# A change to a kernel

A Trainium2 kernel in raw Bass. Each change is traced through the code before it is run; then its result is given, and at the end why.

## The inputs

The reference program's inputs, by name, type and shape:

~~~text
x: float32 [6250, 128]
src: int32 [106250]
dst: int32 [106250]
edge_attr_64: float32 [106250, 64]
edge_type_4: int32 [106250]
L0_gnn_W_rel: float32 [4, 128, 128]
L0_gnn_att_src_rel: float32 [4, 8, 16]
L0_gnn_att_dst_rel: float32 [4, 8, 16]
L0_gnn_bias_rel: float32 [4, 128]
L0_gnn_W_self: float32 [128, 128]
L0_gnn_W_cross: float32 [128, 128]
L0_gnn_att_src_lang: float32 [8, 16]
L0_gnn_att_dst_lang: float32 [8, 16]
L0_gnn_bias_lang: float32 [128]
L1_gnn_We1: float32 [320, 256]
L1_gnn_We2: float32 [256, 128]
L1_gnn_Wn1: float32 [256, 256]
L1_gnn_Wn2: float32 [256, 128]
~~~

## The kernel

This version passes the check below. Parts that the changes do not touch are left out, as marked.

~~~python
import concourse.bass as bass
from concourse import mybir
from contextlib import ExitStack
F32, I32, BF16 = mybir.dt.float32, mybir.dt.int32, mybir.dt.bfloat16
ALU = mybir.AluOpType
ACT = mybir.ActivationFunctionType
AX = mybir.AxisListType
ds = bass.ds
P = 128
N_NODES, N_EDGES = 6250, 106250
C = 128
R, H, D = 4, 8, 16
EF = 64
HID = 256
XR = C + H
TILES = 50
NP = TILES * P
WIN = 64
WINDOWS = -(-N_NODES // WIN)
WSLOTS = NP // WIN
G = 8
STEPS = -(-((N_EDGES + (P - 1) * WINDOWS) // P) // (2 * G)) * (2 * G)
DCOLS = -(-N_EDGES // P)
# ... lines 24 to 31 left out
def flat(ap):
    return ap.rearrange("p a b -> p (a b)")
class Links:
    def __init__(self, eng, sem, start=0):
        self.eng, self.sem, self.n, self.start = eng, sem, 0, start
    def mark(self, ins):
        ins.then_inc(self.sem, 1)
        self.n += 1
# ... lines 40 to 44 left out
def pipeline(eng, groups, ring, stages):
    depth = max(skew for skew, _ in stages)
    head = -(-(depth + ring) // ring) * ring
    assert groups % ring == 0 and groups > head
    def tick(t, h):
        for skew, f in stages:
            if not isinstance(t, int) or 0 <= t - skew < groups:
                f(t - skew, (h - skew) % ring)
    for t in range(head):
        tick(t, t % ring)
    with eng.Fori(head // ring, groups // ring) as i:
        for h in range(ring):
            tick(i * ring + h, h)
    for t in range(groups, groups + depth):
        tick(t, t % ring)
def past(j, n):
    return not isinstance(j, int) or j >= n
def filled(j, slot, ring, inc):
    return (j // ring + 1) * inc if isinstance(j, int) else (j - slot) * (inc // ring) + inc
class Chain:
    def __init__(self, eng, sem, per):
        self.eng, self.sem, self.per, self.n, self.j = eng, sem, per, 0, 0
    def group(self, j):
        assert self.n in (0, self.per), self.n
        self.j, self.n = j, 0
    def mark(self, ins):
        ins.then_inc(self.sem, 1)
        self.n += 1
    def link(self, ins):
        self.mark(ins)
        self.eng.wait_ge(self.sem, self.j * self.per + self.n)
def settle(eng, K):
    eng.sem_inc(K.passed, 1)
def registers(nc, eng, engine, table, k, n, top):
    return nc.values_load_multi_w_load_instructions(table[0:1, ds(k, n)], engines=(engine,), min_val=0, max_val=top)[1]
class Phase:
# ... lines 81 to 87 left out
    def sb(self, name, shape, dt=F32):
        return self.ctx.enter_context(self.nc.sbuf_tensor(f"{self.name}_{name}", shape, dt))
    def ps(self, name, shape):
        n = 1
        for x in shape[1:]:
            n *= x
        t = self.ctx.enter_context(self.nc.psum_tensor(f"{self.name}_{name}", [shape[0], -(-n // 512) * 512], F32))
        if len(shape) == 2:
            return t[:, 0:n]
        dims = dict(zip("bcd", shape[2:]))
        names = " ".join("abcd"[:len(shape) - 1])
        return t[:, 0:n].rearrange(f"p ({names}) -> p {names}", **dims)
# ... lines 100 to 133 left out
def schedule(nc, K, T):
    with Phase(nc, "sched") as ph:
        dst = ph.sb("dst", [P, DCOLS], I32)
        win_i = ph.sb("win_i", [P, DCOLS], I32)
        win = ph.sb("win", [P, DCOLS], BF16)
        junk = ph.sb("junk", [P, DCOLS], BF16)
        below = ph.sb("below", [P, WINDOWS + 1])
        off = ph.sb("off", [P, WINDOWS + 1])
        count = ph.sb("count", [P, WINDOWS], I32)
# ... lines 143 to 154 left out
        s_dst, s_v, s_pe, s_t, s_back = (ph.sem(x) for x in ("dst", "v", "pe", "t", "back"))
# ... lines 156 to 158 left out
        def _(sp):
            sp.dma_start(dst[:, :], T.dst).then_inc(s_dst, 16)
# ... lines 161 to 165 left out
            sp.dma_start(K.reg_w[:, :], T.sched_w.rearrange("(a s) -> a s", a=1)).then_inc(s_back, 16)
            sp.dma_start(K.reg_e[:, :], T.sched_e.rearrange("(a s) -> a s", a=1)).then_inc(s_back, 16)
            sp.dma_start(K.wstep_i[:, :], T.sched_w.rearrange("(a s) -> a s", a=1)[:, 0:STEPS]
                         .to_broadcast([P, STEPS])).then_inc(s_back, 16)
            sp.wait_ge(s_back, 48)
        @block.tensor
        def _(pe):
            pe.wait_ge(s_cnt, WINDOWS + 1)
            pe.matmul(off_ps[:, :], K.ones[:, :], below[:, :], start=True, stop=True).then_inc(s_pe, 1)
        @block.vector
        def _(dve):
# ... lines 177 to 180 left out
            with dve.Fori(0, WINDOWS + 1) as w:
                dve.tensor_scalar(junk[:, :], win[:, :], K.ramp[:, ds(w, 1)], 0.0, ALU.is_lt, ALU.add,
                                  accum_out=below[:, ds(w, 1)]).then_inc(s_cnt, 1)
# ... lines 184 to 208 left out
def node_inputs(nc, K, T):
    with Phase(nc, "node") as ph:
# ... lines 211 to 226 left out
        rows = ph.sb("rows", [P, 2, R, XR])
# ... lines 228 to 232 left out
        s_w, s_x, s_v, s_adiag, s_fold, s_stat, s_var, s_sd, s_norm = (
# ... lines 234 to 238 left out
        def _(sp):
            sp.dma_start(x[:, :, :], T.x.rearrange("(t p) c -> p t c", p=P)).then_inc(s_x, 16)
# ... lines 241 to 245 left out
            def store(t, b):
                sp.wait_ge(s_rel, t + 1)
                sp.wait_ge(s_small, t + 1)
                sp.dma_start(T.xrel.rearrange("(r n) c -> n r c", r=R)[ds(t * P, P), :, :],
                             rows[:, b, :, :]).then_inc(s_st[b], 16)
                sp.dma_start(T.esrc.rearrange("(r n) c -> n r c", r=R)[ds(t * P, P), :, :],
                             rows[:, b, :, C:XR]).then_inc(s_st[b], 16)
# ... lines 253 to 257 left out
        def _(dve):
            L = Links(dve, s_v)
            dve.wait_ge(s_w, 80)
            dve.tensor_tensor(adiag[:, :, :], att[:, :].unsqueeze(2).to_broadcast([P, NA, H]),
                              K.headmask[:, :].unsqueeze(1).to_broadcast([P, NA, H]), ALU.mult).then_inc(s_adiag, 1)
# ... lines 263 to 267 left out
            dve.wait_ge(s_x, 16)
# ... lines 269 to 278 left out
            dve.sem_inc(s_var, 1)
            dve.wait_ge(s_sd, 1)
            L.link(dve.reciprocal(rstd[:, :], rstd[:, :]))
            dve.scalar_tensor_tensor(nmr[:, :], mean[:, :], -1.0, rstd[:, :], ALU.mult, ALU.mult).then_inc(s_norm, 1)
# ... lines 283 to 295 left out
        def _(act):
# ... lines 297 to 304 left out
            def evacuate(t, b):
# ... lines 306 to 308 left out
                act.activation(rows[:, b, :, 0:C], x_ps[b][:, :, :], ACT.Copy).then_inc(s_rel, 1)
            pipeline(act, TILES, 2, [(0, normalize), (1, evacuate)])
        @block.tensor
        def _(pe):
# ... lines 313 to 320 left out
            def transpose(t, b):
                pe.wait_ge(s_h, t + 1)
                if past(t, 2):
                    pe.wait_ge(s_hTs, t - 1)
                pe.transpose(hT_ps[b][:, :], h[:, b, :], K.ident[:, :]).then_inc(s_hT, 1)
            def products(t, b):
# ... lines 327 to 332 left out
                for q in range(2):
                    last = pe.matmul(e_ps[b][:, q, :], hT[:, b, q * WIN:(q + 1) * WIN], flat(w_ed[:, :, :]),
                                     start=True, stop=True)
                last.then_inc(s_prod, 1)
            pipeline(pe, TILES, 2, [(0, transpose), (0, products)])
def relation_maxima(nc, K, T):
    with Phase(nc, "max") as ph:
        GROUPS = STEPS // G
        rec = ph.sb("rec", [P, 2, G, REC], I32)
        idx = ph.sb("idx", [P, 2, G], I32)
# ... lines 343 to 354 left out
        onehot = ph.sb("onehot", [P, 2, G, WIN])
        maxima = ph.sb("maxima", [WIN, WSLOTS, R * H + 1])
        mm = ph.sb("mm", [WIN, WSLOTS, R, H])
        both = ph.sb("both", [WIN, WSLOTS, R, 2, H])
# ... lines 359 to 366 left out
        s_pc, s_prep, s_mc, s_m, s_tr, s_mt, s_scan, s_bk, s_rt, s_oh, s_node, s_acc = (
# ... lines 368 to 371 left out
        def _(sp):
# ... lines 373 to 382 left out
            sp.dma_start(T.valid.rearrange("(w n) r -> n w r", n=WIN), valid[:, :, :]).then_inc(s_out, 16)
            sp.wait_ge(s_out, 32)
        @block.gpsimd
        def _(pool):
            def gather(j, b):
                pool.wait_ge(s_prep, j + 1)
                if past(j, 2):
                    pool.wait_ge(s_m, j - 1)
                settle(pool, K)
                for u in range(G):
                    pool.indirect_dma_start(es[:, b, u, :], None, T.esrc,
                                            bass.IndirectOffsetOnAxis(ap=idx[:, b, u:u + 1], axis=0)).then_inc(s_es[b], 16)
            pipeline(pool, GROUPS, 2, [(0, gather)])
        @block.vector
        def _(dve):
# ... lines 398 to 402 left out
            def prepare(j, b):
                k = j * G
                src, dst, typ, prev, nxt = (rec[:, b, :, c] for c in range(5))
                dve.wait_ge(s_rec[b], filled(j, b, 2, 16 * G))
# ... lines 407 to 421 left out
            def separate(j, b):
                dve.wait_ge(s_es[b], filled(j, b, 2, 16 * G))
                dve.wait_ge(s_prep, j + 1)
                if past(j, 2):
                    dve.wait_ge(s_tr, j - 1)
# ... lines 427 to 434 left out
                dve.tensor_tensor(onehot[:, b, :, :], K.ramp[:, 0:WIN].unsqueeze(1).to_broadcast([P, G, WIN]),
                                  lastloc[:, b, :].unsqueeze(2).to_broadcast([P, G, WIN]), ALU.is_equal).then_inc(s_oh, 1)
            def scan(j, b):
# ... lines 438 to 442 left out
                first = isinstance(j, int) and j == 0
# ... lines 444 to 446 left out
            def keep(j, b):
                dve.wait_ge(s_node, j + 1)
                w = registers(nc, dve, mybir.EngineType.DVE, K.reg_w, j * G, G, WINDOWS - 1)
                for u in range(G):
                    if u or past(j, 1):
                        dve.wait_ge(s_acc, j * G + u)
                    dst = maxima[:, ds(w[u], 1), :].rearrange("n a c -> n (a c)")
                    dve.tensor_tensor(dst, dst, node_ps[b][:, u, :], ALU.add).then_inc(s_acc, 1)
            pipeline(dve, GROUPS, 2, [(4, keep), (3, scan), (2, separate), (0, prepare)])
            L = Links(dve, s_end)
            dve.wait_ge(s_acc, STEPS)
# ... lines 458 to 469 left out
            dve.sem_inc(s_fin, 1)
        @block.scalar
        def _(act):
            def move(j, b):
                act.wait_ge(s_tr, j + 1)
                if past(j, 2):
                    act.wait_ge(s_scan, j - 1)
                act.activation(mT[:, b, :], mT_ps[:, :], ACT.Copy).then_inc(s_mt, 1)
            def move_back(j, b):
# ... lines 479 to 481 left out
                act.activation(runT[:, b, :, 0:R * H], runT_ps[:, :, :], ACT.Copy).then_inc(s_rt, 1)
# ... lines 483 to 485 left out
        def _(pe):
            def transpose(j, b):
                pe.wait_ge(s_m, j + 1)
                if past(j, 1):
                    pe.wait_ge(s_mt, j)
                    pe.wait_ge(s_scan, j)
                settle(pe, K)
                for u in range(G):
                    pe.transpose(mT_ps[:, u * P:(u + 1) * P], m[:, b, u, :], K.ident[:, :])
                for u in range(G):
                    last = pe.matmul(beg_ps[:, u * P:(u + 1) * P], beg[:, b, u:u + 1].to_broadcast([P, R * H]),
                                     K.identb[:, :], start=True, stop=True)
                last.then_inc(s_tr, 1)
            def back(j, b):
# ... lines 500 to 503 left out
                for u in range(G):
                    last = pe.transpose(runT_ps[:, u, :], run[:, b, u * P:(u + 1) * P], K.ident[0:R * H, 0:R * H])
                last.then_inc(s_bk, 1)
            def by_node(j, b):
                pe.wait_ge(s_rt, j + 1)
                pe.wait_ge(s_oh, j + 1)
                if past(j, 2):
                    pe.wait_ge(s_acc, (j - 1) * G)
                for u in range(G):
                    last = pe.matmul(node_ps[b][:, u, :], onehot[:, b, u, :], runT[:, b, u, :], start=True, stop=True)
                last.then_inc(s_node, 1)
            pe.wait_ge(s_init, 2)
            pipeline(pe, GROUPS, 2, [(2, by_node), (1, back), (0, transpose)])
def relation_attention(nc, K, T, acc):
    with Phase(nc, "att") as ph:
        U, RG = 4, 4
        GROUPS = STEPS // U
        S2 = 2 * H
        idx = ph.sb("idx", [P, RG, U], I32)
        xg = ph.sb("xg", [P, RG, U, XR])
        onehot = ph.sb("onehot", [P, RG, U, WIN])
# ... lines 525 to 540 left out
        s_idx, s_oh, s_tr, s_oT, s_dst, s_sc, s_sel, s_p, s_pc, s_px, s_kh, s_sum, s_acc = (
            ph.sem(n) for n in ("idx", "oh", "tr", "oT", "dst", "sc", "sel", "p", "pc", "px", "kh", "sum", "acc"))
        block = ph.block()
        @block.sync
        def _(sp):
            def load(j, b):
# ... lines 547 to 550 left out
                for u in range(U):
                    sp.dma_start(edw[:, b, u, :], T.edm[ds(w[u] * WIN, WIN), :]).then_inc(s_ed[b], 16)
            pipeline(sp, GROUPS, RG, [(0, load)])
        @block.gpsimd
        def _(pool):
            def gather(j, b):
                pool.wait_ge(s_idx, j + 1)
                if past(j, RG):
                    pool.wait_ge(s_px, j - RG + 1)
                settle(pool, K)
                for u in range(U):
                    pool.indirect_dma_start(xg[:, b, u, :], None, T.xrel,
                                            bass.IndirectOffsetOnAxis(ap=idx[:, b, u:u + 1], axis=0)).then_inc(s_xg[b], 16)
            pipeline(pool, GROUPS, RG, [(0, gather)])
        @block.vector
        def _(dve):
            dve.memset(acc[:, :, :, :], 0.0).then_inc(s_acc, 1)
            dve.wait_ge(s_acc, 1)
            sc, pc = Chain(dve, s_sc, 4), Chain(dve, s_pc, 1)
            def indices(j, b):
                dve.tensor_copy(idx[:, b, :], K.idx[:, ds(j * U, U)]).then_inc(s_idx, 1)
            def hots(j, b):
                if past(j, RG):
                    dve.wait_ge(s_tr, j - RG + 1)
                dve.tensor_tensor(mask[:, b, :, :], K.ramp[:, 0:R].unsqueeze(1).to_broadcast([P, U, R]),
                                  K.typ[:, ds(j * U, U)].unsqueeze(2).to_broadcast([P, U, R]), ALU.is_equal)
                dve.tensor_tensor(onehot[:, b, :, :], K.ramp[:, 0:WIN].unsqueeze(1).to_broadcast([P, U, WIN]),
                                  K.loc[:, ds(j * U, U)].unsqueeze(2).to_broadcast([P, U, WIN]), ALU.is_equal).then_inc(s_oh, 1)
            def keyhots(j, b):
                if past(j, 2):
                    dve.wait_ge(s_sum, (j - 1) * U)
                for u in range(U):
                    last = dve.tensor_scalar(keyhot[:, b % 2, u, :], K.ramp[:, :], K.key[:, ds(j * U + u, 1)], None, ALU.is_equal)
                last.then_inc(s_kh, 1)
            def select(j, b):
                dve.wait_ge(s_dst, j + 1)
                dve.wait_ge(s_oh, j + 1)
# ... lines 588 to 591 left out
                dve.wait_ge(s_xg[b], filled(j, b, RG, 16 * U))
# ... lines 593 to 597 left out
            def weigh(j, b):
                dve.wait_ge(s_p, j + 1)
                if past(j, RG):
                    dve.wait_ge(s_sum, (j - RG + 1) * U)
                pc.group(j)
                pc.link(dve.tensor_scalar(px[:, b, :, C:XR], p[:, b, :, :], 1.0, None, ALU.min))
                dve.tensor_tensor(px[:, b, :, 0:C].rearrange("p u (h d) -> p u h d", h=H),
                                  xg[:, b, :, 0:C].rearrange("p u (h d) -> p u h d", h=H),
                                  px[:, b, :, C:XR].unsqueeze(3).to_broadcast([P, U, H, D]), ALU.mult).then_inc(s_px, 1)
            def add(j, b):
                w = registers(nc, dve, mybir.EngineType.DVE, K.reg_w, j * U, U, WINDOWS - 1)
                for u in range(U):
                    dve.wait_ge(s_sum, j * U + u + 1)
                    dve.wait_ge(s_acc, j * U + u + 1)
                    dst = acc[:, ds(w[u], 1), :, :].rearrange("n a b c -> n (a b c)")
                    dve.tensor_tensor(dst, dst, flat(sum_ps[u][:, :, :]), ALU.add).then_inc(s_acc, 1)
            pipeline(dve, GROUPS, RG, [(4, add), (3, weigh), (2, select), (2, keyhots), (1, hots), (0, indices)])
            dve.wait_ge(s_acc, STEPS + 1)
        @block.scalar
        def _(act):
            def move(j, b):
                act.wait_ge(s_tr, j + 1)
                if past(j, RG):
                    act.wait_ge(s_dst, j - RG + 1)
                act.activation(onehotT[:, b, :], oT_ps[0][:, :], ACT.Copy).then_inc(s_oT, 1)
# ... lines 623 to 629 left out
        def _(pe):
            def transpose(j, b):
                pe.wait_ge(s_oh, j + 1)
                if past(j, 1):
                    pe.wait_ge(s_oT, j)
                settle(pe, K)
                for u in range(U):
                    last = pe.transpose(oT_ps[0][:, u * P:(u + 1) * P], onehot[:, b, u, :], K.ident[:, :])
                last.then_inc(s_tr, 1)
            def expand(j, b):
                pe.wait_ge(s_oT, j + 1)
                pe.wait_ge(s_ed[b], filled(j, b, RG, 16 * U))
                if past(j, 2):
                    pe.wait_ge(s_sel, j - 1)
                for u in range(U):
                    last = pe.matmul(dst_ps[b % 2][:, u, :], onehotT[:, b, u * P:(u + 1) * P], edw[:, b, u, :],
                                     start=True, stop=True)
                last.then_inc(s_dst, 1)
            def sums(j, b):
                pe.wait_ge(s_kh, j + 1)
                pe.wait_ge(s_px, j + 1)
                for u in range(U):
                    if past(j, 1):
                        pe.wait_ge(s_acc, (j - 1) * U + u + 2)
                    for q in range(2):
                        last = pe.matmul(sum_ps[u][:, q, :], keyhot[:, b % 2, u, q * P:(q + 1) * P], px[:, b, u, :],
                                         start=True, stop=True)
                    last.then_inc(s_sum, 1)
            pipeline(pe, GROUPS, RG, [(2, sums), (0, transpose), (0, expand)])
def node_update(nc, K, T, acc):
# ... lines 660 to 696 left out
    with Phase(nc, "mix") as ph:
        M = R + 1
        CR = C + H
# ... lines 700 to 739 left out
        def _(sp):
# ... lines 741 to 755 left out
            for tab in T.sums:
                rows = tab.rearrange("(a p f) c -> a p (f c)", p=P, f=4)
                for a in range(rows.shape[0]):
                    sp.dma_start(rows[a, :, :], zero[:, :]).then_inc(s_zd, 16)
            sp.wait_ge(s_zd, 16 * 2 * rows.shape[0])
# ... lines 761 to 763 left out
        def _(dve):
            dve.wait_ge(s_w, 80)
            dve.tensor_scalar(adiag[:, :], K.headmask[:, :], att[:, 2 * R:2 * R + 1], None, ALU.mult).then_inc(s_adiag, 1)
            dve.tensor_scalar(hide[:, :, :], valid[:, :, :], 1.0, BIG, ALU.subtract, ALU.mult).then_inc(s_adiag, 1)
# ... lines 768 to 771 left out
            def logits(t, b):
                dve.wait_ge(s_ent, t + 1)
                dve.wait_ge(s_in[b], filled(t, b, 2, 32))
# ... lines 775 to 785 left out
            def mix(t, b):
# ... lines 787 to 790 left out
                e.link(dve.tensor_tensor(ex[:, b, :, :], ex[:, b, :, :], den[:, :].unsqueeze(1).to_broadcast([P, M, H]), ALU.mult))
                e.link(dve.tensor_tensor(prod[:, :, :].rearrange("p m (h d) -> p (m h) d", h=H),
                                         ent[:, b, :, :].rearrange("p m (h d) -> p (m h) d", h=H),
                                         flat(ex[:, b, :, :]).unsqueeze(2).to_broadcast([P, M * H, D]), ALU.mult))
# ... lines 795 to 801 left out
            pipeline(dve, TILES, 2, [(1, mix), (0, logits)])
        @block.scalar
        def _(act):
            def move(t, b):
# ... lines 806 to 808 left out
                act.activation(gT[:, b, :], gT_ps[b][:, :], ACT.Copy).then_inc(s_gTs, 1)
            def entries(t, b):
# ... lines 811 to 813 left out
                for q in range(2):
                    act.activation(ent[:, b, 1 + 2 * q:3 + 2 * q, :], h_ps[b][q][:, :, 0:C], ACT.Copy)
                    last = act.activation(ls[:, b, 1 + 2 * q:3 + 2 * q, :], h_ps[b][q][:, :, C:CR], ACT.Copy)
                last.then_inc(s_ent, 1)
# ... lines 818 to 822 left out
            pipeline(act, TILES, 2, [(1, exponentials), (0, move), (0, entries)])
        @block.tensor
        def _(pe):
# ... lines 826 to 829 left out
            def transpose(t, b):
                if past(t, 2):
                    pe.wait_ge(s_gTs, t - 1)
                pe.wait_ge(s_g, t + 1)
                for u in range(4):
                    last = pe.transpose(gT_ps[b][:, u * P:(u + 1) * P], g[:, b, u, :], K.ident[:, :])
                last.then_inc(s_gT, 1)
            def project(t, b):
# ... lines 838 to 841 left out
                for r in range(R):
                    last = pe.matmul(h_ps[b][r // 2][:, r % 2, :], g4[:, r, :], w_c[:, :], start=True, stop=True)
                last.then_inc(s_h, 1)
            pipeline(pe, TILES, 2, [(1, project), (0, transpose)])
def edge_inputs(nc, K, T, h1T):
    with Phase(nc, "edgein") as ph:
# ... lines 848 to 853 left out
        w = ph.sb("w", [P, 2, HID])
        h = ph.sb("h", [P, 2, C])
        hT = ph.sb("hT", [P, 2, P])
        ab = ph.sb("ab", [P, 2, 2 * HID])
        hT_ps = [ph.ps(f"hT_ps{b}", [P, P]) for b in range(2)]
        ab_ps = [ph.ps(f"ab_ps{b}", [P, 2 * HID]) for b in range(2)]
        s_w, s_x, s_v, s_stat, s_var, s_sd, s_norm, s_h, s_hT, s_hTs, s_ab, s_abs, s_prep = (
            ph.sem(n) for n in ("w", "x", "v", "stat", "var", "sd", "norm", "h", "hT", "hTs", "ab", "abs", "prep"))
        s_st = [ph.sem(f"st{b}") for b in range(2)]
        valid = ph.sb("valid", [P, STEPS])
        inside = ph.sb("inside", [P, STEPS])
        srci = ph.sb("srci", [P, STEPS], I32)
        part = ph.sb("part", [P, STEPS], I32)
        block = ph.block()
        @block.sync
        def _(sp):
            sp.dma_start(x[:, :, :], T.x1.rearrange("(t p) c -> p t c", p=P)).then_inc(s_x, 16)
            sp.dma_start(w[:, :, :], T.We1[0:2 * C, :].rearrange("(s i) o -> i s o", s=2)).then_inc(s_w, 16)
            def store(t, b):
                sp.wait_ge(s_abs, t + 1)
                sp.dma_start(T.ab[ds(t * P, P), :], ab[:, b, :]).then_inc(s_st[b], 16)
            pipeline(sp, TILES, 2, [(0, store)])
# ... lines 876 to 878 left out
        def _(dve):
            L = Links(dve, s_v)
            dve.wait_ge(s_x, 16)
            chain = Chain(dve, s_stat, 4)
            def statistics(t, b):
                chain.group(t)
                chain.link(dve.bn_stats(stats[:, b, :], x[:, ds(t, 1), :].rearrange("p a c -> p (a c)")))
                settle(dve, K)
                chain.link(dve.bn_aggr(mv[:, b, :], stats[:, b, :]))
                chain.mark(dve.tensor_copy(mean[:, ds(t, 1)], mv[:, b, 0:1]))
                chain.mark(dve.tensor_scalar(rstd[:, ds(t, 1)], mv[:, b, 1:2], EPS, None, ALU.add))
            pipeline(dve, TILES, 2, [(0, statistics)])
            dve.wait_ge(s_stat, 4 * TILES)
            dve.sem_inc(s_var, 1)
            dve.wait_ge(s_sd, 1)
            L.link(dve.reciprocal(rstd[:, :], rstd[:, :]))
            dve.scalar_tensor_tensor(nmr[:, :], mean[:, :], -1.0, rstd[:, :], ALU.mult, ALU.mult).then_inc(s_norm, 1)
# ... lines 896 to 901 left out
            pipeline(dve, TILES, 2, [(0, evacuate)])
            L.mark(dve.tensor_scalar(valid[:, :], K.loc[:, :], 0.0, None, ALU.is_ge))
            L.link(dve.tensor_scalar(inside[:, :], K.loc[:, :], float(WIN), None, ALU.is_lt))
            L.link(dve.tensor_tensor(valid[:, :], valid[:, :], inside[:, :], ALU.mult))
            L.link(dve.scalar_tensor_tensor(K.srcv[:, :], K.src[:, :], 1.0, valid[:, :], ALU.add, ALU.mult))
            L.mark(dve.scalar_tensor_tensor(K.rowd[:, :], K.src[:, :], K.trash[:, 0:1], valid[:, :], ALU.subtract, ALU.mult))
            L.link(dve.tensor_copy(srci[:, :], K.srcv[:, :]))
            L.link(dve.tensor_scalar(part[:, :], srci[:, :], 7, None, ALU.arith_shift_right))
            L.link(dve.tensor_copy(K.src_hi[:, :], part[:, :]))
            L.link(dve.tensor_scalar(part[:, :], srci[:, :], P - 1, None, ALU.bitwise_and))
            L.link(dve.tensor_copy(K.src_lo[:, :], part[:, :]))
        @block.scalar
        def _(act):
            act.wait_ge(s_var, 1)
            act.activation(rstd[:, :], rstd[:, :], ACT.Sqrt).then_inc(s_sd, 1)
            act.wait_ge(s_norm, 1)
            def normalize(t, b):
                if past(t, 2):
                    act.wait_ge(s_hT, t - 1)
                act.activation(h[:, b, :], x[:, ds(t, 1), :].rearrange("p a c -> p (a c)"), ACT.Relu,
                               bias=nmr[:, ds(t, 1)], scale=rstd[:, ds(t, 1)]).then_inc(s_h, 1)
            def evacuate(t, b):
                act.wait_ge(s_ab, t + 1)
                if past(t, 2):
                    act.wait_ge(s_st[b], (t - b) * 8)
                act.activation(ab[:, b, :], ab_ps[b][:, :], ACT.Copy).then_inc(s_abs, 1)
            pipeline(act, TILES, 2, [(0, normalize), (1, evacuate)])
        @block.tensor
        def _(pe):
            pe.wait_ge(s_w, 16)
            def transpose(t, b):
                pe.wait_ge(s_h, t + 1)
                if past(t, 2):
                    pe.wait_ge(s_hTs, t - 1)
                pe.transpose(hT_ps[b][:, :], h[:, b, :], K.ident[:, :]).then_inc(s_hT, 1)
            def products(t, b):
                pe.wait_ge(s_hTs, t + 1)
                if past(t, 2):
                    pe.wait_ge(s_abs, t - 1)
                pe.matmul(ab_ps[b][:, :], hT[:, b, :], flat(w[:, :, :]), start=True, stop=True).then_inc(s_ab, 1)
            pipeline(pe, TILES, 2, [(0, transpose), (0, products)])
def edge_messages(nc, K, T, fwd):
# ... lines 944 to 949 stand in the diff
        shi = ph.sb("shi", [P, RG, U], BF16)
        slo = ph.sb("slo", [P, RG, U], BF16)
        dup = ph.sb("dup", [P, RG, U])
        rowf = ph.sb("rowf", [P, U])
        onehot = ph.sb("onehot", [P, RG, U, WIN])
        same = ph.sb("same", [P, 2, U, P])
        junk = ph.sb("junk", [P, U, P])
        ga = ph.sb("ga", [P, RG, U, 2 * HID])
        lt = ph.sb("lt", [P, RG, U, P])
        rw = ph.sb("rw", [P, 2, U, 2 * HID])
        xs = ph.sb("xs", [P, 2, 2 * HID])
        hid = ph.sb("hid", [P, 2, U, 2 * HID])
# ... lines 962 to 970 stand in the diff
        s_sum = [ph.sem(f"sum{u}") for u in range(U)]
        (s_w, s_idx, s_oh, s_tr, s_oT, s_same, s_row, s_pre, s_x, s_hid, s_edge, s_acc, s_bs, s_rc) = (
            ph.sem(n) for n in ("w", "idx", "oh", "tr", "oT", "same", "row", "pre", "x", "hid", "edge", "acc", "bs", "rc"))
        block = ph.block()
        @block.sync
        def _(sp):
            for b in range(2):
                for u in range(U):
                    for q in range(2):
                        sp.dma_start(rw[WIN:P, b, u, q * HID:(q + 1) * HID], T.We1[2 * C:2 * C + EF, :]).then_inc(s_w, 16)
            sp.wait_ge(s_w, 16 * 4 * U)
            def features(j, b):
                e = registers(nc, sp, mybir.EngineType.SP, K.reg_e, j * U, U, N_EDGES)
                if past(j, RG):
                    sp.wait_ge(s_pre, (j - RG + 1) * U)
                    settle(sp, K)
                for u in range(U):
                    sp.dma_start(lt[WIN:P, b, u, :], T.efT[:, ds(e[u], P)]).then_inc(s_ef[b], 16)
            def windows(j, b):
                w = registers(nc, sp, mybir.EngineType.SP, K.reg_w, j * U, U, WINDOWS - 1)
                if past(j, 2):
                    sp.wait_ge(s_pre, (j - 1) * U)
                    settle(sp, K)
                for u in range(U):
                    sp.dma_start(rw[0:WIN, b % 2, u, :], T.ab[ds(w[u] * WIN, WIN), :]).then_inc(s_rw[b % 2], 16)
# ... lines 996 to 1028 stand in the diff
                if past(j, RG):
                    dve.wait_ge(s_edge, (j - RG + 1) * U)
                k = ds(j * U, U)
                dve.tensor_copy(shi[:, b, :], K.src_hi[:, k])
                dve.tensor_copy(slo[:, b, :], K.src_lo[:, k])
# ... lines 1034 to 1079 stand in the diff
            def move(j, b):
                act.wait_ge(s_tr, j + 1)
                if past(j, RG):
                    act.wait_ge(s_pre, (j - RG + 1) * U)
                act.activation(lt[0:WIN, b, :, :], oT_ps[:, :].rearrange("n (u p) -> n u p", u=U), ACT.Copy).then_inc(s_oT, 1)
            def sums(j, b):
                for u in range(U):
# ... lines 1087 to 1094 stand in the diff
            def transpose(j, b):
# ... lines 1096 to 1102 stand in the diff
                for u in range(U):
# ... lines 1104 to 1134 stand in the diff
        bsum = ph.sb("bsum", [P, 2, HID])
        x = ph.sb("x", [P, 2, C])
        hsum = ph.sb("hsum", [P, 2, 2, P])
        red = ph.sb("red", [P, 2, P])
        hcur = ph.sb("hcur", [P, 2, P])
        z = ph.sb("z", [P, 2, 2, P])
        zl = ph.sb("zl", [P, 2, 2, P])
        y = ph.sb("y", [P, 2, C])
        we2 = ph.sb("we2", [P, 2, C])
        wn1 = ph.sb("wn1", [P, 2, HID])
        wn2 = ph.sb("wn2", [P, 2, C])
        bT_ps = [ph.ps(f"bT_ps{b}", [P, 2, P]) for b in range(2)]
        red_ps = [ph.ps(f"red_ps{b}", [P, P]) for b in range(2)]
        z_ps = [ph.ps(f"z_ps{b}", [P, 2, P]) for b in range(2)]
        y_ps = [ph.ps(f"y_ps{b}", [P, C]) for b in range(2)]
        s_in = [ph.sem(f"in{b}") for b in range(2)]
        s_st = [ph.sem(f"st{b}") for b in range(2)]
        s_w, s_b, s_bT, s_hs, s_red, s_reds, s_z, s_zs, s_zl, s_y, s_out = (
            ph.sem(n) for n in ("w", "b", "bT", "hs", "red", "reds", "z", "zs", "zl", "y", "o"))
        block = ph.block()
        @block.sync
        def _(sp):
            sp.dma_start(we2[:, :, :], T.We2.rearrange("(q i) o -> i q o", q=2)).then_inc(s_w, 16)
            sp.dma_start(wn1[:, :, :], T.Wn1.rearrange("(q i) o -> i q o", q=2)).then_inc(s_w, 16)
            sp.dma_start(wn2[:, :, :], T.Wn2.rearrange("(q i) o -> i q o", q=2)).then_inc(s_w, 16)
            def load(t, b):
                if past(t, 2):
                    sp.wait_ge(s_out, t - 1)
                for q in range(2):
                    sp.dma_start(tab[:, b, q, :], T.sums[q][ds(t * P, P), :]).then_inc(s_in[b], 16)
                sp.dma_start(x[:, b, :], T.x1[ds(t * P, P), :]).then_inc(s_in[b], 16)
            def store(t, b):
                sp.wait_ge(s_out, t + 1)
                sp.dma_start(T.out[ds(t * P, P), :], y[:, b, :]).then_inc(s_st[b], 16)
            pipeline(sp, TILES, 2, [(1, store), (0, load)])
# ... lines 1170 to 1172 left out
        def _(dve):
            def gather(t, b):
                dve.wait_ge(s_in[b], filled(t, b, 2, 48))
                if past(t, 2):
                    dve.wait_ge(s_bT, t - 1)
                dve.tensor_copy(hcur[:, b, :], h1T[:, ds(t * P, P)])
                dve.tensor_tensor(bsum[:, b, :], tab[:, b, 0, :], tab[:, b, 1, :], ALU.add).then_inc(s_b, 1)
            def both(t, b):
# ... lines 1181 to 1183 left out
                for q in range(2):
                    last = dve.tensor_tensor(hsum[:, b, q, :].rearrange("f (w n) -> f w n", n=WIN),
                                             bT_ps[b][:, q, :].rearrange("f (w n) -> f w n", n=WIN),
                                             fwd[:, ds(t * 2, 2), q, :], ALU.add)
                last.then_inc(s_hs, 1)
            def activate(t, b):
                dve.wait_ge(s_zs, t + 1)
                if past(t, 2):
                    dve.wait_ge(s_y, t - 1)
                dve.scalar_tensor_tensor(zl[:, b, :, :], z[:, b, :, :], SLOPE1, z[:, b, :, :], ALU.mult, ALU.max).then_inc(s_zl, 1)
# ... lines 1194 to 1199 left out
            pipeline(dve, TILES, 2, [(1, activate), (1, residual), (0, gather), (0, both)])
        @block.scalar
        def _(act):
            def reduced(t, b):
# ... lines 1204 to 1206 left out
                act.activation(red[:, b, :], red_ps[b][:, :], ACT.Copy).then_inc(s_reds, 1)
            def hidden(t, b):
# ... lines 1209 to 1211 left out
                act.activation(z[:, b, :, :], z_ps[b][:, :, :], ACT.Copy).then_inc(s_zs, 1)
            pipeline(act, TILES, 2, [(0, reduced), (0, hidden)])
        @block.tensor
        def _(pe):
            pe.wait_ge(s_w, 48)
            def transpose(t, b):
                pe.wait_ge(s_b, t + 1)
                if past(t, 2):
                    pe.wait_ge(s_hs, t - 1)
                for q in range(2):
                    last = pe.transpose(bT_ps[b][:, q, :], bsum[:, b, q * P:(q + 1) * P], K.ident[:, :])
                last.then_inc(s_bT, 1)
            def reduce(t, b):
# ... lines 1225 to 1227 left out
                for q in range(2):
                    last = pe.matmul(red_ps[b][:, :], we2[:, q, :], hsum[:, b, q, :], start=(q == 0), stop=(q == 1))
                last.then_inc(s_red, 1)
            def hidden(t, b):
# ... lines 1232 to 1234 left out
                for q in range(2):
                    pe.matmul(z_ps[b][:, q, :], wn1[:, 0, q * P:(q + 1) * P], hcur[:, b, :], start=True, stop=False)
                    last = pe.matmul(z_ps[b][:, q, :], wn1[:, 1, q * P:(q + 1) * P], red[:, b, :], start=False, stop=True)
                last.then_inc(s_z, 1)
            def output(t, b):
# ... lines 1240 to 1242 left out
                for q in range(2):
                    last = pe.matmul(y_ps[b][:, :], zl[:, b, q, :], wn2[:, q, :], start=(q == 0), stop=(q == 1))
                last.then_inc(s_y, 1)
            pipeline(pe, TILES, 2, [(1, output), (0, transpose), (0, reduce), (0, hidden)])
class Namespace:
    pass
def build(nc, T):
    with Phase(nc, "k") as ph:
        K = Namespace()
        K.ramp, K.part, K.grid = ph.sb("ramp", [P, 256]), ph.sb("part", [P, 1]), ph.sb("grid", [P, KC])
        K.ident, K.below, K.ones = ph.sb("ident", [P, P]), ph.sb("below", [P, P]), ph.sb("ones", [P, P])
        K.identb, K.identb128 = ph.sb("identb", [P, P], BF16), ph.sb("identb128", [P, P], BF16)
        K.headmask, K.trash = ph.sb("headmask", [P, H]), ph.sb("trash", [P, 1])
        K.reg_w, K.reg_e = ph.sb("reg_w", [1, P * KC], I32), ph.sb("reg_e", [1, P * KC], I32)
        K.loc, K.src = ph.sb("loc", [P, STEPS]), ph.sb("src", [P, STEPS], I32)
        K.passed = ph.sem("passed")
        constants(nc, K)
        with Phase(nc, "l0") as l0:
            K.key, K.typ, K.idx = l0.sb("key", [P, STEPS]), l0.sb("typ", [P, STEPS]), l0.sb("idx", [P, STEPS], I32)
            with Phase(nc, "ed") as e:
                K.wbase, K.wstep_i = e.sb("wbase", [P, STEPS]), e.sb("wstep_i", [P, STEPS], I32)
                K.ed = e.sb("ed", [WIN, WSLOTS, R * H])
# ... lines 1265 to 1270 left out
        with Phase(nc, "l1") as l1:
            K.srcv, K.rowd = l1.sb("srcv", [P, STEPS]), l1.sb("rowd", [P, STEPS])
            K.src_hi, K.src_lo = l1.sb("src_hi", [P, STEPS], BF16), l1.sb("src_lo", [P, STEPS], BF16)
            h1T = l1.sb("h1T", [P, NP])
            edge_inputs(nc, K, T, h1T)
            fwd = l1.sb("fwd", [P, WSLOTS, 2, WIN])
            edge_messages(nc, K, T, fwd)
            outputs(nc, K, T, fwd, h1T)
def kernel(x, src, dst, edge_attr_64, edge_type_4, L0_gnn_W_rel, L0_gnn_att_src_rel, L0_gnn_att_dst_rel, L0_gnn_bias_rel,
# ... lines 1280 to 1286 left out
    src, dst, typ = (np.asarray(a).astype(np.int32) for a in (src, dst, edge_type_4))
    rec = np.zeros((EPAD, REC), np.int32)
    rec[:, 1] = rec[:, 3] = rec[:, 4] = PAD_DST
    rec[:N_EDGES, 0], rec[:N_EDGES, 1], rec[:N_EDGES, 2] = src, dst, typ
    rec[1:, 3], rec[:-1, 4] = rec[:-1, 1], rec[1:, 1]
    all_dst = np.full((P * DCOLS,), PAD_DST, np.int32)
    all_dst[:N_EDGES] = dst
# ... lines 1294 to 1308 left out
    T = Namespace()
    for name, a in given.items():
        T.__dict__[name] = nc.dram_tensor(f"in_{name}", a.shape, mybir.dt.from_np(a.dtype), kind="ExternalInput").ap()
    inner = lambda name, shape, dt=F32: nc.dram_tensor(name, shape, dt, kind="Internal").ap()
    T.sched_w, T.sched_e = inner("sched_w", (P * KC,), I32), inner("sched_e", (P * KC,), I32)
    T.xrel, T.esrc, T.srow = inner("xrel", (R * NP, XR)), inner("esrc", (R * NP, H)), inner("srow", (NP, C + 2 * H))
    T.edm, T.valid = inner("edm", (NP, R * 2 * H)), inner("valid", (NP, R))
    T.x1, T.ab = inner("x1", (NP, C)), inner("ab", (NP, 2 * HID))
    T.sums = [inner(f"sums{q}", (SUM_ROWS, HID)) for q in range(2)]
    T.out = nc.dram_tensor("out", (NP, C), F32, kind="ExternalOutput").ap()
# ... lines 1319 to 1321 left out
~~~

## The check

Each version is built for the chip and then run in the instruction-level simulator with its race detector on. The run must end, and the outputs must be finite and agree with the reference within bounds. A version can fail by a data race, a semaphore race, a deadlock, NaN or inf, wrong values, a read of memory that it has not written, or a refusal by the build. The simulator fills memory that was never written with NaN and refuses most reads of bytes that still belong to an earlier tile.

## Change 1, to the kernel above

~~~diff
--- before.py
+++ after.py
@@ -944,6 +944,7 @@
     with Phase(nc, "msg") as ph:
         U, RG = 4, 4
         GROUPS = STEPS // U
+        SUM_LAG, ADD_LAG = 2, 3
         idx = ph.sb("idx", [P, RG, U], I32)
         sidx = ph.sb("sidx", [P, RG, U], I32)
         srcv = ph.sb("srcv", [P, RG, U])
@@ -962,9 +963,9 @@
         bsum = ph.sb("bsum", [P, U, HID])
         oT_ps = ph.ps("oT_ps", [WIN, U * P])
         src_ps = ph.ps("src_ps", [P, U, P])
-        pre_ps = [ph.ps(f"pre_ps{b}", [P, 2 * HID]) for b in range(2)]
-        fwd_ps = [ph.ps(f"fwd_ps{b}", [P, 2, WIN]) for b in range(2)]
-        bwd_ps = [ph.ps(f"bwd_ps{b}", [P, HID]) for b in range(2)]
+        pre_ps = [ph.ps(f"pre_ps{u}", [P, 2 * HID]) for u in range(U)]
+        fwd_ps = ph.ps("fwd_ps", [P, 2, 2 * WIN])
+        bwd_ps = ph.ps("bwd_ps", [P, 2, HID])
         s_ga = [ph.sem(f"ga{b}") for b in range(RG)]
         s_ef = [ph.sem(f"ef{b}") for b in range(RG)]
         s_rw = [ph.sem(f"rw{b}") for b in range(2)]
@@ -996,33 +997,36 @@
             pipeline(sp, GROUPS, RG, [(0, features), (0, windows)])
         @block.gpsimd
         def _(pool):
-            def gather(j, b):
-                pool.wait_ge(s_idx, j + 1)
+            def scatter(j, b, u):
+                if u == 0:
+                    pool.wait_ge(s_row, j + 1)
+                pool.wait_ge(s_bs, j * U + u + 1)
+                if u >= 2:
+                    pool.wait_ge(s_sum[u - 2], (j + 1) * 16)
+                elif past(j, 1):
+                    pool.wait_ge(s_sum[u + 2], j * 16)
+                settle(pool, K)
+                pool.indirect_dma_start(T.sums[u % 2], bass.IndirectOffsetOnAxis(ap=sidx[:, b, u:u + 1], axis=0),
+                                        bsum[:, u, :], None, compute_op=ALU.add).then_inc(s_sum[u], 16)
+            def gather(j, b, u):
+                if u == 0:
+                    pool.wait_ge(s_idx, j + 1)
                 if past(j, RG):
-                    pool.wait_ge(s_x, (j - RG + 1) * U)
+                    pool.wait_ge(s_x, (j - RG) * U + u + 1)
                 settle(pool, K)
-                for u in range(U):
-                    pool.indirect_dma_start(ga[:, b, u, :], None, T.ab,
-                                            bass.IndirectOffsetOnAxis(ap=idx[:, b, u:u + 1], axis=0)).then_inc(s_ga[b], 16)
-            def scatter(j, b):
-                pool.wait_ge(s_row, j + 1)
-                for u in range(U):
-                    pool.wait_ge(s_bs, j * U + u + 1)
-                    if u >= 2:
-                        pool.wait_ge(s_sum[u - 2], (j + 1) * 16)
-                    elif past(j, 1):
-                        pool.wait_ge(s_sum[u + 2], j * 16)
-                    settle(pool, K)
-                    pool.indirect_dma_start(T.sums[u % 2], bass.IndirectOffsetOnAxis(ap=sidx[:, b, u:u + 1], axis=0),
-                                            bsum[:, u, :], None, compute_op=ALU.add).then_inc(s_sum[u], 16)
-            pipeline(pool, GROUPS, RG, [(4, scatter), (0, gather)])
+                pool.indirect_dma_start(ga[:, b, u, :], None, T.ab,
+                                        bass.IndirectOffsetOnAxis(ap=idx[:, b, u:u + 1], axis=0)).then_inc(s_ga[b], 16)
+            stages = []
+            for u in range(U):
+                stages += [(5, lambda j, b, u=u: scatter(j, b, u)), (0, lambda j, b, u=u: gather(j, b, u))]
+            pipeline(pool, GROUPS, RG, stages)
             for u in range(U):
                 pool.wait_ge(s_sum[u], 16 * GROUPS)
         @block.vector
         def _(dve):
             dve.memset(fwd[:, :, :, :], 0.0).then_inc(s_acc, 1)
             dve.wait_ge(s_acc, 1)
-            rc = Chain(dve, s_rc, 1 + U)
+            rc = Chain(dve, s_rc, 1)
             def indices(j, b):
                 dve.tensor_copy(idx[:, b, :], K.src[:, ds(j * U, U)]).then_inc(s_idx, 1)
             def hots(j, b):
@@ -1034,46 +1038,61 @@
                 dve.tensor_copy(srcv[:, b, :], K.srcv[:, k])
                 dve.tensor_tensor(onehot[:, b, :, :], K.ramp[:, 0:WIN].unsqueeze(1).to_broadcast([P, U, WIN]),
                                   K.loc[:, k].unsqueeze(2).to_broadcast([P, U, WIN]), ALU.is_equal).then_inc(s_oh, 1)
-            def sources(j, b):
-                dve.wait_ge(s_tr, j + 1)
-                dve.wait_ge(s_oh, j + 1)
+            def compare(j, b, u):
+                if u == 0:
+                    dve.wait_ge(s_tr, j + 1)
+                    dve.wait_ge(s_oh, j + 1)
                 if past(j, 2):
-                    dve.wait_ge(s_edge, (j - 1) * U)
-                for u in range(U):
-                    last = dve.tensor_scalar(same[:, b % 2, u, :], src_ps[:, u, :], srcv[:, b, u:u + 1], None, ALU.is_equal)
+                    dve.wait_ge(s_edge, (j - 2) * U + u + 1)
+                dve.tensor_scalar(same[:, b % 2, u, :], src_ps[:, u, :], srcv[:, b, u:u + 1], None, ALU.is_equal)
+            def count(j, b, u):
+                dve.scalar_tensor_tensor(junk[:, u, :], src_ps[:, u, :], srcv[:, b, u:u + 1], K.below[:, :],
+                                         ALU.is_equal, ALU.mult, accum_out=dup[:, b, u:u + 1]).then_inc(s_same, 1)
+            def rows(j, b):
+                if isinstance(j, int) and j == 0:
+                    for u in range(U):
+                        compare(j, b, u)
+                        count(j, b, u)
+                dve.wait_ge(s_same, (j + 1) * U)
                 rc.group(j)
-                for u in range(U):
-                    rc.mark(dve.scalar_tensor_tensor(junk[:, u, :], src_ps[:, u, :], srcv[:, b, u:u + 1], K.below[:, :],
-                                                     ALU.is_equal, ALU.mult, accum_out=dup[:, b, u:u + 1]))
-                dve.wait_ge(s_rc, rc.j * rc.per + rc.n)
-                dve.sem_inc(s_same, 1)
                 rc.link(dve.scalar_tensor_tensor(rowf[:, :], dup[:, b, :], 0.0, K.rowd[:, ds(j * U, U)], ALU.is_equal, ALU.mult))
                 if past(j, RG):
                     for u in range(U):
                         dve.wait_ge(s_sum[u], (j - RG + 1) * 16)
                 dve.tensor_scalar(sidx[:, b, :], rowf[:, :], K.trash[:, 0:1], None, ALU.add).then_inc(s_row, 1)
-            def activate(j, b):
-                dve.wait_ge(s_ga[b], filled(j, b, RG, 16 * U))
-                for u in range(U):
-                    dve.wait_ge(s_pre, j * U + u + 1)
-                    if u >= 2 or past(j, 1):
-                        dve.wait_ge(s_hid, j * U + u - 1)
-                    if past(j, 2) and u == 0:
-                        dve.wait_ge(s_edge, (j - 1) * U)
-                    dve.tensor_tensor(xs[:, u % 2, 0:HID], pre_ps[u % 2][:, 0:HID], ga[:, b, u, HID:2 * HID], ALU.add)
-                    dve.tensor_tensor(xs[:, u % 2, HID:2 * HID], pre_ps[u % 2][:, HID:2 * HID], ga[:, b, u, 0:HID],
+            def add(n, u, w):
+                dve.wait_ge(s_edge, n + 1)
+                dve.wait_ge(s_acc, n + 1)
+                dst = fwd[:, ds(w, 1), :, :].rearrange("f a c n -> f (a c n)")
+                dve.tensor_tensor(dst, dst, fwd_ps[:, u % 2, :], ALU.add).then_inc(s_acc, 1)
+            def steps(j, b):
+                first, final = isinstance(j, int) and j == 0, isinstance(j, int) and j == GROUPS - 1
+                skip = ADD_LAG if first else 0
+                w = registers(nc, dve, mybir.EngineType.DVE, K.reg_w, j * U - ADD_LAG + skip, U - skip, WINDOWS - 1)
+                for u in range(U):
+                    n = j * U + u
+                    if u >= skip:
+                        add(n - ADD_LAG, (u - ADD_LAG) % U, w[u - skip])
+                    if u == 0:
+                        dve.wait_ge(s_ga[b], filled(j, b, RG, 16 * U))
+                    dve.wait_ge(s_pre, n + 1)
+                    if past(j, 1) or u >= 2:
+                        dve.wait_ge(s_hid, n - 1)
+                    dve.tensor_tensor(xs[:, u % 2, 0:HID], pre_ps[u][:, 0:HID], ga[:, b, u, HID:2 * HID], ALU.add)
+                    dve.tensor_tensor(xs[:, u % 2, HID:2 * HID], pre_ps[u][:, HID:2 * HID], ga[:, b, u, 0:HID],
                                       ALU.add).then_inc(s_x, 1)
-                    dve.wait_ge(s_x, j * U + u + 1)
+                    if not final:
+                        compare(j + 1, (b + 1) % RG, u)
+                        count(j + 1, (b + 1) % RG, u)
+                    dve.wait_ge(s_x, n + 1)
+                    if past(j, 2):
+                        dve.wait_ge(s_edge, (j - 2) * U + u + 1)
                     dve.scalar_tensor_tensor(hid[:, b % 2, u, :], xs[:, u % 2, :], SLOPE1, xs[:, u % 2, :],
                                              ALU.mult, ALU.max).then_inc(s_hid, 1)
-            def add(j, b):
-                w = registers(nc, dve, mybir.EngineType.DVE, K.reg_w, j * U, U, WINDOWS - 1)
-                for u in range(U):
-                    dve.wait_ge(s_edge, j * U + u + 1)
-                    dve.wait_ge(s_acc, j * U + u + 1)
-                    dst = fwd[:, ds(w[u], 1), :, :].rearrange("f a c n -> f (a c n)")
-                    dve.tensor_tensor(dst, dst, flat(fwd_ps[u % 2][:, :, :]), ALU.add).then_inc(s_acc, 1)
-            pipeline(dve, GROUPS, RG, [(3, add), (2, activate), (2, sources), (1, hots), (0, indices)])
+            pipeline(dve, GROUPS, RG, [(2, steps), (1, rows), (0, hots), (0, indices)])
+            w = registers(nc, dve, mybir.EngineType.DVE, K.reg_w, STEPS - ADD_LAG, ADD_LAG, WINDOWS - 1)
+            for n in range(STEPS - ADD_LAG, STEPS):
+                add(n, n % U, w[n - STEPS + ADD_LAG])
             dve.wait_ge(s_acc, STEPS + 1)
         @block.scalar
         def _(act):
@@ -1087,8 +1106,8 @@
                     act.wait_ge(s_edge, j * U + u + 1)
                     if past(j, 1):
                         act.wait_ge(s_sum[u], j * 16)
-                    act.activation(bsum[:, u, :], bwd_ps[u % 2][:, :], ACT.Copy).then_inc(s_bs, 1)
-            pipeline(act, GROUPS, RG, [(1, sums), (0, move)])
+                    act.activation(bsum[:, u, :], bwd_ps[:, u % 2, :], ACT.Copy).then_inc(s_bs, 1)
+            pipeline(act, GROUPS, RG, [(2, sums), (0, move)])
         @block.tensor
         def _(pe):
             pe.wait_ge(s_w, 16 * 4 * U)
@@ -1096,7 +1115,7 @@
                 pe.wait_ge(s_oh, j + 1)
                 if past(j, 1):
                     pe.wait_ge(s_oT, j)
-                    pe.wait_ge(s_same, j)
+                    pe.wait_ge(s_same, j * U)
                 settle(pe, K)
                 for u in range(U):
                     pe.transpose(oT_ps[:, u * P:(u + 1) * P], onehot[:, b, u, :], K.ident[:, :])
@@ -1104,31 +1123,36 @@
                     pe.matmul(src_ps[:, u, :], shi[:, b, u:u + 1].to_broadcast([P, P]), K.identb128[:, :], start=True, stop=False)
                     last = pe.matmul(src_ps[:, u, :], slo[:, b, u:u + 1].to_broadcast([P, P]), K.identb[:, :], start=False, stop=True)
                 last.then_inc(s_tr, 1)
-            def before(j, b, u):
+            def after(n, j, b, u):
+                pe.wait_ge(s_hid, n + 1)
+                pe.wait_ge(s_same, n + 1)
                 if past(j, 1) or u >= 2:
-                    pe.wait_ge(s_x, j * U + u - 1)
-                pe.matmul(pre_ps[u % 2][:, :], lt[:, b, u, :], rw[:, b % 2, u, :], start=True, stop=True).then_inc(s_pre, 1)
-            def after(j, b, u):
-                pe.wait_ge(s_hid, j * U + u + 1)
-                if past(j, 1) or u >= 2:
-                    pe.wait_ge(s_acc, j * U + u)
-                    pe.wait_ge(s_bs, j * U + u - 1)
+                    pe.wait_ge(s_acc, n)
+                    pe.wait_ge(s_bs, n - 1)
                 for q in range(2):
-                    pe.matmul(fwd_ps[u % 2][:, q, :], hid[:, b % 2, u, HID + q * P:HID + (q + 1) * P], onehot[:, b, u, :],
-                              start=True, stop=True)
-                pe.matmul(bwd_ps[u % 2][:, :], same[:, b % 2, u, :], hid[:, b % 2, u, 0:HID],
+                    pe.matmul(fwd_ps[:, u % 2, q * WIN:(q + 1) * WIN], hid[:, b % 2, u, HID + q * P:HID + (q + 1) * P],
+                              onehot[:, b, u, :], start=True, stop=True)
+                pe.matmul(bwd_ps[:, u % 2, :], same[:, b % 2, u, :], hid[:, b % 2, u, 0:HID],
                           start=True, stop=True).then_inc(s_edge, 1)
-            def multiply(j, b):
+            def steps(j, b):
                 pe.wait_ge(s_oT, j + 1)
                 pe.wait_ge(s_ef[b], filled(j, b, RG, 16 * U))
                 pe.wait_ge(s_rw[b % 2], (j // 2 + 1) * 16 * U if isinstance(j, int) else (j - b % 2) * 8 * U + 16 * U)
                 for u in range(U):
-                    before(j, b, u)
-            def summing(j, b):
-                pe.wait_ge(s_same, j + 1)
-                for u in range(U):
-                    after(j, b, u)
-            pipeline(pe, GROUPS, RG, [(2, summing), (1, multiply), (0, transpose)])
+                    n = j * U + u
+                    if past(j, 1):
+                        pe.wait_ge(s_x, n - U + 1)
+                    pe.matmul(pre_ps[u][:, :], lt[:, b, u, :], rw[:, b % 2, u, :], start=True, stop=True).then_inc(s_pre, 1)
+                    if u >= SUM_LAG:
+                        after(n - SUM_LAG, j, b, u - SUM_LAG)
+                    elif past(j, 1):
+                        after(n - SUM_LAG, j - 1, (b - 1) % RG, u - SUM_LAG + U)
+                    if u == 0 and not (isinstance(j, int) and j == GROUPS - 1):
+                        transpose(j + 1, (b + 1) % RG)
+            transpose(0, 0)
+            pipeline(pe, GROUPS, RG, [(0, steps)])
+            for n in range(STEPS - SUM_LAG, STEPS):
+                after(n, GROUPS - 1, (GROUPS - 1) % RG, n % U)
 def outputs(nc, K, T, fwd, h1T):
     with Phase(nc, "out") as ph:
         tab = ph.sb("tab", [P, 2, 2, HID])
~~~

### Trace

1. The hunks, in order.
 - Constants: `SUM_LAG, ADD_LAG = 2, 3`.
 - PSUM: `pre_ps` goes from 2 to 4 tiles. `fwd_ps` and `bwd_ps` become one tile each, with halves picked by `u % 2`.
 - Pool: scatter and gather interleave per `u`. The scatter skew goes from 4 to 5, and the gather wait on `s_x` becomes per step.
 - DVE: `sources` is split into `compare`, `count` and `rows`; `s_same` now counts per step; `activate` and `add` merge into `steps`; a three-add tail follows.
 - ACT: the new `bwd_ps` index, and `sums` skew 2.
 - PE: `transpose` waits `s_same` at `j * U`. `steps` interleaves `pre`, `after` and the next group's `transpose`; a prologue `transpose(0, 0)` and a two-step tail are added.

2. Constants. WINDOWS = 98. (106250 + 127·98)//128 = 927, rounded up to a multiple of 16: STEPS = 928. GROUPS = 232, RG = 4, U = 4.

3. PSUM space. `oT_ps` has 512 columns (1 bank), `src_ps` 512 (1), `pre_ps` 4 × 512 (4), `fwd_ps` 256 padded to 512 (1), `bwd_ps` 512 (1). The total is 8 banks, exactly the capacity. Each matmul writes at most 512 columns inside one bank.

4. Can merging `fwd_ps` and `bwd_ps` expose a bank conflict? `after(n)` waits `s_acc >= n`. The memset gives 1, so this proves adds 0 to n-2 done. It also waits `s_bs >= n - 1`, which proves copies 0 to n-2 done. Of PE, copy n-1 needs only `s_edge >= n`, so ACT may read one half of the `bwd_ps` bank while PE writes the other half for step n. `add(n-1)` against `after(n)` on `fwd_ps` is the same. The bytes are disjoint, but the Trainium skill's PSUM page says two engines in one bank and quadrant collide even at disjoint columns. No printed wait separates them. Whether they overlap depends on timing: between `after(n-1)` and `after(n)`, PE must also issue `pre(n+2)` with 512 columns. This stays open as a possible conflict.

5. Does a merged bank lose an accumulation? Every `fwd_ps` and `bwd_ps` matmul is `start=True, stop=True`, so clearing the bank's written bits disturbs no open sum. That suspicion closes.

6. DVE first trips. The pipeline depth is 2, so the head is 8 ticks. Tick 0: hots(0), indices(0). Tick 1: rows(0) runs `compare` and `count` for group 0, making `s_same` 4, once `transpose(0, 0)` has given `s_tr` = 1. Tick 2: steps(0) with skip = 3, so only u = 3 adds, namely step 0. It also compares group 1, whose transpose PE issues inside steps(0) at u = 0. hots(1) ran in tick 1, so `s_oh` = 2 is available. rows(1) then waits `s_same >= 8`, which steps(0) supplied.

7. Buffer reuse on DVE. `same[:, b % 2, u, :]` for group j was last read by `after` of group j-2, step u; the wait `(j - 2) * U + u + 1` covers exactly that edge. `hid` uses the same expression. `xs` reuse waits `s_hid >= n - 1`, the activation of step n-2. `pre_ps[u]` reuse waits `s_x >= n - 3`, which is step n-4, the tile's previous reader. These close.

8. Pool and ACT order. gather(t, u) waits for x of step 4(t-4)+u, which the preceding scatter(t-5) does not withhold: that x needs add(n-3), edge n-3 and copies through n-5, and hence a scatter no later than step n-9, already issued. In ACT tick 2, `sums(0)` comes before `move(2)`. Its last copy needs `after(3)`, issued at PE step 5 in group 1, whose `move(1)` ran in tick 1. No cycle is seen in the early trips.

9. A middle trip, j = 100 on PE. steps(100): pre(400), after(398), then transpose(101). This waits `s_oh >= 102`, `s_oT >= 101` and `s_same >= 404`. DVE hots(101) runs in tick 101, before steps(100) in tick 102. `s_same` reaches 404 with the counts of group 100, made in DVE steps(99). Satisfied.

10. The last trip on PE: is `transpose(j + 1)` skipped for j = 231? The guard is `not (isinstance(j, int) and j == GROUPS - 1)`, so it needs a Python integer. `pipeline(pe, GROUPS, RG, [(0, steps)])` has depth 0 and head -(-(0 + 4) // 4) * 4 = 4. The loop is `eng.Fori(head // ring, groups // ring)`, i from 1 to 57, and j = 57·4 + 3 = 231 is the last loop body. The closing unrolled range is `range(232, 232 + 0)`, which is empty. So j = 231 is the symbolic `i * ring + h`; `isinstance(j, int)` is false there, as `past` itself assumes. The guard therefore never suppresses the call.

11. The consequence. In the last loop trip PE enters transpose(232), whose first line is `pe.wait_ge(s_oh, j + 1)`, a wait for 233. The only increment of `s_oh` printed is the one at the end of `hots`, and the `0 <= t - skew < groups` test with the loop gives it once per j from 0 to 231, so 232 in all. The wait can never be met. PE stops after pre(928 - 4 = 924) and after(922), so `s_pre` stays at 925.

12. Who waits on PE then? DVE steps(231) at u = 1 waits `s_pre >= 926`. ACT's sums for group 231 and the pool's last scatters wait behind it. Nothing releases them.

13. Does DVE have the same fault? Its depth is 2, so steps(231) falls in the unrolled tick 233, with integer j. `final` is true there and `compare(232)` is skipped. DVE's guard works; only PE's, at depth 0, does not.

14. Weighing. The halves sharing a bank (step 4) are a possible conflict that depends on overlap, and could be reported earlier in the run. The extra transpose(232) is certain on every schedule: its wait asks for 233 from a semaphore that ends at 232. The forecast is a hang near the end of `edge_messages`, with the bank conflict as the main rival.

Verdict before the run: it deadlocks (chance of passing: 3 in 100).

### Result

The version failed with a data race.

~~~text
PsumBankConflict: PSUM bank conflict (core 0): PE WRITE(msg_bwd_ps) and the earlier Activation READ(msg_bwd_ps) both use PSUM bank 7, partitions 0-31, and nothing orders them: the earlier instruction is Activation instruction #1251 and engine PE is only synchronized with Activation instructions through #1249.
Prior Instruction I-10224 : ACT Activation wait:S[msg_edge]>=1 out=[dt.float32@msg_bsum_set:[[1024, 128], [1, 256]]] in=[dt.float32@msg_bwd_ps_set:[[512, 128], [1, 256]], 0, 1, 0] func=ActivationFunctionType.Copy  update:S[msg_bs]++1
Current Instruction I-10513 :  PE Matmult out=[dt.float32@msg_bwd_ps_set+256:[[512, 128], [1, 256]]] in=[dt.float32@msg_hid_set+512:[[4096, 128], [1, 256]], dt.float32@msg_same_set+128:[[1024, 128], [1, 128]]] start_tensor_calc=True stop_tensor_calc=True tile_size=(128, 128) tile_position=(0, 0)  update:S[msg_edge]++1
~~~

## Trying a fix

Step 4 found it: Activation #1251 is copy 0 of `msg_bwd_ps`; I-10513, at offset 256, is `after(1)`, which waits for neither `s_bs` nor `s_acc`. Both counts must rise by one, `fwd_ps` being alike. Steps 10 and 11's hang needs mending too.

~~~diff
--- before.py
+++ after.py
@@ -1090,5 +1090,5 @@
                     dve.scalar_tensor_tensor(hid[:, b % 2, u, :], xs[:, u % 2, :], SLOPE1, xs[:, u % 2, :],
                                              ALU.mult, ALU.max).then_inc(s_hid, 1)
-            pipeline(dve, GROUPS, RG, [(2, steps), (1, rows), (0, hots), (0, indices)])
+            pipeline(dve, GROUPS, RG, [(0, indices), (3, steps), (2, rows), (1, hots)])
             w = registers(nc, dve, mybir.EngineType.DVE, K.reg_w, STEPS - ADD_LAG, ADD_LAG, WINDOWS - 1)
             for n in range(STEPS - ADD_LAG, STEPS):
@@ -1127,7 +1127,7 @@
                 pe.wait_ge(s_hid, n + 1)
                 pe.wait_ge(s_same, n + 1)
-                if past(j, 1) or u >= 2:
-                    pe.wait_ge(s_acc, n)
-                    pe.wait_ge(s_bs, n - 1)
+                if past(j, 1) or u >= 1:
+                    pe.wait_ge(s_acc, n + 1)
+                    pe.wait_ge(s_bs, n)
                 for q in range(2):
                     pe.matmul(fwd_ps[:, u % 2, q * WIN:(q + 1) * WIN], hid[:, b % 2, u, HID + q * P:HID + (q + 1) * P],
@@ -1151,5 +1151,5 @@
                         transpose(j + 1, (b + 1) % RG)
             transpose(0, 0)
-            pipeline(pe, GROUPS, RG, [(0, steps)])
+            pipeline(pe, GROUPS, RG, [(1, steps)])
             for n in range(STEPS - SUM_LAG, STEPS):
                 after(n, GROUPS - 1, (GROUPS - 1) % RG, n % U)
~~~

`after(n)` now follows add and copy n-1. PE skew 1 makes j = 231 an integer, so transpose(232) goes. Copy 4 needs scatter(0), behind gather(4), whose indices(4) followed steps(2): a hidden deadlock. With `indices` first and `steps` at skew 3, only steps(0) must precede. `idx` reuse stays safe, since steps(t-4) waited for its gathers. A pass is likely; a missed cycle is the main risk. Chance of passing: 84 in 100.

The patched version passed the check.

The run confirms the patch as a whole; no hunk was tested alone, and it was not run on a chip. The patch cures the conflict by ordering PE behind the readers of the shared banks. It gives up the overlap of `after(n)` with add and copy n-1. The forecast's "hidden deadlock" comes from a recount of the printed waits and was never run.

## Why change 1 failed

The deciding rule comes from the check's message and the Trainium skill's PSUM page: two engines on one bank and quadrant must be ordered, even at disjoint columns.

Before the change `fwd_ps` and `bwd_ps` were two tiles each, and `ps` pads a tile to 512 columns. Each parity therefore had its own bank, and waits that covered step n-2 covered that bank's last reader. With both halves in one bank, the last reader is step n-1.

A chip would be harmed whenever the accesses overlap: that page reports `PSUM_COLLISION` and wrong read data. No chip run is shown.

The trace in hindsight. Step 4 found the right bank sharing but left it as "a possible conflict", and step 14 ranked it below the hang. It assumed that overlap in time decides; the check asks whether anything orders the pair, and step 4 itself had written "No printed wait separates them". That already made the conflict certain for the check.

Step 4 also stated that `after(n)` waits `s_acc >= n` and `s_bs >= n - 1` without applying the guard `if past(j, 1) or u >= 2:`. For n = 0 and n = 1 neither wait is issued. Running n = 1 by hand would have shown the conflict in the first group, long before transpose(232).

Step 8 closed the pool's order too early. It weighed the gather's wait on `s_x` but left out `pool.wait_ge(s_idx, j + 1)`. In the failing version indices(4) follows steps(2), which needs pre(11) and so after(8). That needs copy 4, hence scatter(0, 0), which the pool issues only after gather(4). By this recount the cycle closes in the early trips; it was not run.

Step 10 and the `s_oh` count of step 11 hold by a recount, but that hang was not run either. By the recount of the early cycle PE already stops at `after(6)`, whose wait `s_bs >= 5` needs copy 4. So PE would not reach pre(924) and DVE would not reach steps(231), against steps 11 and 12, and step 14 was wrong to call transpose(232) certain on every schedule. In the patched version `[(1, steps)]` makes the head 8 and puts j = 231 in the unrolled tick 232, where the guard sees an integer.

To carry over. When separate PSUM tiles are merged into halves of one bank, recheck every wait against another engine's accesses to the other half, including first steps whose guard skips the wait. An unordered pair of accesses from two engines, such as this PE write and Activation read, in one bank and quadrant already fails this check, so rank it by where it first occurs and not by likely overlap.
